# A change to a kernel

A Trainium2 kernel in raw Bass. Each change is traced through the code before it is run; then its result is given, and at the end why.

## The kernel

This version passes the check below. Parts that the changes do not touch are left out, as marked.

~~~python
from contextlib import ExitStack
import concourse.bass as bass
from concourse import mybir
ALU = mybir.AluOpType
ACT = mybir.ActivationFunctionType
AX = mybir.AxisListType
F32 = mybir.dt.float32
I32 = mybir.dt.int32
P = 128
# ... lines 10 to 16 stand in the diff
    GROUPS, _, FK, IMG2 = x_patches.shape
    SEQ = 2
    IMG = IMG2 // SEQ
    TXT = txt_t.shape[-1]
    T = 1 + IMG + TXT
    TOK = SEQ * T
    DM = out.shape[2]
    DC = DM // P
    DI = d_skip.shape[0] * d_skip.shape[1]
    CH = DI // P
    NQ = 4
    DQ = P // NQ
    J = P // DQ
    NI = a_log.shape[3]
    NS = NQ * NI
    UNITS = CH * NI
# ... lines 33 to 35 left out
    R = w_dt.shape[0]
    H = sw3.shape[0]
    BATCH = GROUPS * SEQ
    ROWS = BATCH * T
    XRING, SLOTS, HRING = 8, 2, 5
    LEAD = 4
# ... lines 42 to 52 stand in the diff
    out_rows = out.rearrange("b t d -> (b t) d")
    with ExitStack() as whole:
        def sem(name):
            return whole.enter_context(nc.semaphore(name))
        def sb_in(stack, name, shape, dt=F32):
            return stack.enter_context(nc.sbuf_tensor(name, shape, dt))
        psum = whole.enter_context(nc.psum_tensor("psum", [P, 8, 512], F32))
# ... lines 60 to 70 left out
        with ExitStack() as ctx:
            def sb(name, shape, dt=F32):
                return sb_in(ctx, name, shape, dt)
# ... lines 74 to 77 left out
            win = sb("win", [P, DC, 2 * DI])
# ... lines 79 to 96 left out
            ident = sb("ident", [P, P])
# ... lines 98 to 109 left out
            xs = sb("xs", [P, 2, CH, TOK])
            sz = sb("sz", [P, 2, CH, TOK])
# ... lines 112 to 118 stand in the diff
            xr = sb("xr", [P, XRING, J, TOK])
            y = sb("y", [P, 2, CH, TOK])
            h2 = sb("h2", [P, 2, SEQ, DM])
            plus = sb("plus", [P, T])
            st2 = sb("st2", [P, SEQ, 6])
# ... lines 124 to 128 left out
            gate = sb("gate", [P, TOK])
# ... lines 130 to 136 stand in the diff
            gb = sb("gb", [P, 1 + E])
# ... lines 138 to 150 left out
            best = sb("best", [P, MT])
# ... lines 152 to 162 stand in the diff
            eb3_rows = sb("eb3_rows", [E, 2, DM])
# ... lines 164 to 172 left out
            a1 = in_ring[:, 0:MT * E * H].rearrange("p (m e h) -> p m e h", m=MT, e=E)
            zt = in_ring[:, MT * E * H:(MT + 2) * E * H].rearrange("p (m e t) -> p m e t", m=2, e=E)
# ... lines 175 to 180 stand in the diff
            YB, AB, BB, CB = 4, 5, 6, 7
            def slot(k):
                lo = (k % SLOTS) * 1024
# ... lines 184 to 189 stand in the diff
                    return soft[:].rearrange("p c t -> p (c t)")[:, 0:SEQ * DM].rearrange("p (s d) -> p s d", s=SEQ)
# ... lines 191 to 229 left out
            const_pool = sem("const_pool")
# ... lines 231 to 267 left out
            scattered = sem("scattered")
# ... lines 269 to 275 stand in the diff
            GATE_STEPS = 17
# ... lines 277 to 291 left out
            z_mm = sem("z_mm")
# ... lines 293 to 296 left out
            b_in = sem("b_in")
# ... lines 298 to 304 left out
            delta_done = sem("delta_done")
# ... lines 306 to 311 stand in the diff
            c_dve = sem("c_dve")
            c_pool = sem("c_pool")
            red_mm = sem("red_mm")
            y_done = sem("y_done")
            h2_mm = sem("h2_mm")
            h2_ev = sem("h2_ev")
# ... lines 318 to 342 left out
            const_loads = [
# ... lines 344 to 347 left out
                (b3[:], sb3.partition_broadcast(P)), (lng[:], s_ln_g), (lnb[:], s_ln_b),
            ]
# ... lines 350 to 356 stand in the diff
            def need(e, semaphore, value):
                if not isinstance(value, int) or value > 0:
                    e.wait_ge(semaphore, value)
            def runs(g):
                return not isinstance(g, int) or 0 <= g < GROUPS
            def over_steps(e, body, first=None, ready=None, later=None, last=None):
                for i in range(-2, GROUPS + 1):
# ... lines 364 to 370 left out
                        later()
# ... lines 372 to 381 stand in the diff
                    def load_patches(g):
# ... lines 383 to 396 left out
                    def spread(rows, dst, half, done):
                        for q in range(NQ):
# ... lines 399 to 405 stand in the diff
# ... lines 406 to 413 left out
                    def rows_out(buf, p, lo, done):
                        for q in range(NQ):
# ... lines 416 to 426 stand in the diff
                            sp.wait_ge(u_done, 1 + half)
                            keep_u(0, half)
                            spread_delta(0, half)
# ... lines 430 to 435 stand in the diff
# ... lines 436 to 441 left out
                    def body(i):
# ... lines 443 to 450 left out
# ... lines 451 to 459 stand in the diff
# ... lines 460 to 488 left out
                    sp.wait_ge(const_pool, CONST_POOL)
                    for a in range(2):
# ... lines 491 to 496 stand in the diff
                        for dst, src in EW:
                            sp.dma_start(dst, src).then_inc(ew_in, 16)
                    def expert_biases():
# ... lines 500 to 505 stand in the diff
# ... lines 506 to 511 left out
                def _(pe):
# ... lines 513 to 530 left out
                    def center(g):
                        pe.wait_ge(img_done, g + 1)
                        pe.wait_ge(txt_in, 16 * SEQ * (g + 1))
                        for c in range(DC):
                            for k in range(DC):
                                mm = pe.matmul(pair(CB)[:, c], (cent_d if c == k else neg_mean)[:], h0[:, g % HRING, k],
                                               start=(k == 0), stop=(k == DC - 1))
                        mm.then_inc(cent_mm, 1)
                    def var(g):
                        pe.wait_ge(sq_done, g + 1)
                        for k in range(DC):
                            mm = pe.matmul(var_ps, mean_w[:], sq[:, k], start=(k == 0), stop=(k == DC - 1))
                        mm.then_inc(var_mm, 1)
                    def proj_x(g, p, half):
                        if half == 0:
                            pe.wait_ge(xh_done, g + 1)
                        elif runs(g - 4):
                            pe.wait_ge(x2t_ev, g - 3)
                        else:
                            need(pe, delta_done, 2 * g)
                        project(p, x_bank(half), 2 * half * P).then_inc(xi_mm, 1)
                    def convolve(g, half):
                        pe.wait_ge(xi_ev, 2 * g + 1 + half)
                        for c in range(2):
                            at = 2 * half + c
                            for t in range(TAPS):
                                mm = pe.matmul(conv_bank(half)[:, c].rearrange("p (s t) -> p s t", s=SEQ), conv_d[:, at, t],
                                               xi[:, at, :, t:t + T], start=(t == 0), stop=(t == TAPS - 1))
                        mm.then_inc(conv_mm, 1)
# ... lines 560 to 571 left out
                    def proj_bcdt(g, p):
                        if isinstance(g, int) and g == 0:
                            pe.wait_ge(const_in, CONST_IN)
                        pe.wait_ge(xs_done, 2 * g + 2)
                        for c in range(CH):
                            mm = pe.matmul(dbl_ps, wx[:, c], xs[:, p, c], start=(c == 0), stop=(c == CH - 1))
                        mm.then_inc(dbl_mm, 1)
# ... lines 579 to 589 left out
                    def reduce_states(i, k):
# ... lines 591 to 597 left out
                        for j in range(J):
# ... lines 599 to 604 stand in the diff
# ... lines 605 to 617 left out
                    def h2_turn(g):
# ... lines 619 to 626 left out
                        mm.then_inc(x2t_mm, 1)
                    def ffn_in(g):
                        pe.wait_ge(x2t_ev, g + 1)
                        if g < GROUPS - 2:
# ... lines 631 to 637 stand in the diff
                                               start=(k == 0), stop=(k == DC - 1))
                        mm.then_inc(f12_mm, 1)
                    def v_center(g):
                        pe.wait_ge(v_done, g + 1)
                        if runs(g + 3):
                            pe.wait_ge(sz_done, 2 * g + 7)
                        elif g == GROUPS - 3:
                            pe.wait_ge(h2_ev, GROUPS)
                        pe.matmul(vc_ps(g), cent_h[:], vv_of(g), start=True, stop=True).then_inc(vc_mm, 1)
                    def v_var(g):
                        pe.wait_ge(vsq_done, g + 1)
                        pe.matmul(vvar_ps(g), mean_w[:], vsq[:], start=True, stop=True).then_inc(vvar_mm, 1)
# ... lines 650 to 659 left out
                    def bias_rows():
                        pe.wait_ge(ew_in, EW_IN)
                        pe.wait_ge(pool_c, 4)
                        pe.wait_ge(sz_done, 2 * GROUPS)
                        for x in range(E):
                            mm = pe.matmul(psum[0:E, CB, 0:DM], selb_e[:, x], e3[:, x], start=(x == 0), stop=(x == E - 1))
                        mm.then_inc(eb3_mm, 1)
                    def before_first():
# ... lines 668 to 672 left out
                        var(1)
                        for half in range(2):
# ... lines 675 to 680 stand in the diff
                        out_proj(GROUPS - 1)
                        h2_turn(GROUPS - 2)
# ... lines 683 to 686 left out
                    def body(i):
                        p = i % 2
                        if i == -1:
                            return before_first()
                        if i == GROUPS:
                            return after_last()
                        for k in range(UNITS):
                            if i == GROUPS - 1 and k == 13:
# ... lines 695 to 700 stand in the diff
                                tokens(i + 2, 1)
                            if k == 1 and runs(i + 1):
                                proj_bcdt(i + 1, 1 - p)
                            if k == 2 and runs(i + 2):
                                center(i + 2)
                            if k == 3 and runs(i - 3):
                                ffn_out(i - 3)
                            if k == 3 and runs(i + 1):
                                proj_delta(i + 1)
                            if k == 7 and runs(i - 1):
                                out_proj(i - 1)
                            if k == 6 and runs(i - 2):
                                h2_turn(i - 2)
                            if k == 9 and runs(i - 2):
                                ffn_in(i - 2)
                            if k == 9 and runs(i + 2):
                                convolve(i + 2, 0)
                            if k == 13 and runs(i + 1):
                                proj_z(i + 1, 1 - p, 0)
                            if k == 13 and runs(i + 1):
                                proj_z(i + 1, 1 - p, 1)
                            if k == 12 and runs(i + 2):
                                convolve(i + 2, 1)
                            if k == 7 and runs(i + 2):
                                proj_x(i + 2, p, 0)
                            if k == 5 and runs(i + 2):
                                var(i + 2)
                            if k == 7 and runs(i + 2):
                                proj_x(i + 2, p, 1)
                            if k == 1 and runs(i - 3):
                                v_var(i - 3)
                    def idle_turns(n):
                        for _ in range(n):
                            pe.matmul(psum[:, YB, 0:P], mean_w[:], mean_w[:], start=True, stop=True)
                    def first():
                        pe.wait_ge(const_pool, CONST_POOL)
# ... lines 737 to 768 left out
                    def gates(m):
# ... lines 770 to 772 left out
                        for k in range(DC):
                            mm = pe.matmul(psum[:, CB, m * (1 + E):(m + 1) * (1 + E)], xmt[:, k, m], gw[:, k],
# ... lines 775 to 785 stand in the diff
                            for k in range(DC):
                                mm = pe.matmul(psum[:, 2 * j + half, :], xmt[:, k, m],
                                               (e1, e2)[j][:, k, half * 512:(half + 1) * 512],
                                               start=(k == 0), stop=(k == DC - 1))
                        mm.then_inc(h12_mm, 1)
# ... lines 791 to 844 left out
                def _(act):
                    def exps(i, p, k):
                        c, n, v = k // NI, k % NI, UNITS * i + k
                        if k == 0:
# ... lines 849 to 864 stand in the diff
                        nc.scalar.activation(xh[:, p], pair(CB), ACT.Copy).then_inc(cent_done, 1)
# ... lines 866 to 877 left out
                    def x_silu(g, p, half):
# ... lines 879 to 883 left out
                        ins.then_inc(xs_done, 1)
                    def z_silu(g, p, half):
                        act.wait_ge(z_mm, 2 * g + 1 + half)
                        need(act, y_done, CH // 2 * (g - 2) + half + 1)
                        nc.scalar.activation(sz[:, p, 2 * half:2 * half + 2], z_bank(half), ACT.Silu).then_inc(sz_done, 1)
# ... lines 889 to 894 stand in the diff
                        need(act, delta_done, 2 * g)
# ... lines 896 to 975 left out
                    def body(i):
# ... lines 977 to 981 left out
                        for k in range(UNITS):
                            if runs(i):
# ... lines 984 to 989 stand in the diff
# ... lines 990 to 1106 left out
                def _(dve):
# ... lines 1108 to 1121 stand in the diff
                                                cbc[:, p, k % NI].unsqueeze(1).to_broadcast([P, J, TOK]),
                                                ALU.mult).then_inc(c_dve, 1)
                    def y_out(g, p, half):
                        dve.wait_ge(red_mm, UNITS * g + 2 * NI * (half + 1))
                        need(dve, h2_mm, g - 1)
                        nc.vector.tensor_tensor(y[:, p, 2 * half:2 * half + 2], pair(YB), sz[:, p, 2 * half:2 * half + 2],
                                                ALU.mult).then_inc(y_done, 1)
# ... lines 1129 to 1149 left out
                    def delta_out(g):
                        dve.wait_ge(spl_done, g + 1)
                        need(dve, u_done, 2 * g)
                        for half in range(2):
                            dve.wait_ge(delta_out_s[half], 16 * (g + 2))
                        nc.vector.scalar_tensor_tensor(out=in_banks(delta), in0=dt_banks, scalar=0.0, in1=in_banks(soft),
                                                       op0=ALU.max, op1=ALU.add).then_inc(delta_done, 2)
# ... lines 1157 to 1161 left out
                    def ln2_ready(g):
                        dve.wait_ge(st2_done, g + 1)
                        need(dve, lv2_done, g)
                    def ln2_moments(g):
                        for s in range(SEQ):
# ... lines 1167 to 1175 stand in the diff
                        else:
                            ffn_free(dve, g)
                        nc.vector.scalar_tensor_tensor(out=vv_of(g), in0=f12_ps(g)[:, 1], scalar=b2[:, 0:1], in1=gate_of(g),
                                                       op0=ALU.add, op1=ALU.mult).then_inc(v_done, 1)
# ... lines 1180 to 1198 left out
                    def body(i):
# ... lines 1200 to 1202 left out
                            return before_first()
                        if i == GROUPS:
                            return after_last()
                        for k in range(UNITS):
                            if k == 1 and runs(i - 2):
# ... lines 1208 to 1233 stand in the diff
                        ins.then_inc(idx_step, 1)
                        dve.wait_ge(idx_step, count[0])
# ... lines 1236 to 1399 left out
                def _(pool):
# ... lines 1401 to 1418 stand in the diff
                                                cbc[:, p, k % NI].unsqueeze(1).to_broadcast([P, J, TOK]),
                                                ALU.mult).then_inc(c_pool, 1)
                    def u_out(g, p):
                        pool.wait_ge(delta_done, 2 * g + 2)
                        if g == 0:
                            pool.wait_ge(u_done, 1)
                            nc.gpsimd.tensor_tensor(u[:, 2:], delta[:, 2:], xs[:, p, 2:], ALU.mult).then_inc(u_done, 1)
# ... lines 1426 to 1431 stand in the diff
# ... lines 1432 to 1438 left out
                    def body(i):
                        p = i % 2
                        q = 1 - p
# ... lines 1442 to 1448 stand in the diff
# ... lines 1449 to 1453 left out
                    nc.gpsimd.memset(ident[:], 0.0).then_inc(const_pool, 1)
                    nc.gpsimd.memset(mean_w[:], 1.0 / DM).then_inc(const_pool, 1)
                    nc.gpsimd.memset(plus[:], 1.0).then_inc(const_pool, 1)
# ... lines 1457 to 1466 stand in the diff
                    pool.wait_ge(idx_step, IDX_STEPS)
                    pool.wait_ge(h2_out, 16 * GROUPS)
                    for m in range(MT):
                        nc.gpsimd.indirect_dma_start(out=hg[:, m], out_offset=None, in_=h2_scratch,
# ... lines 1471 to 1477 stand in the diff
# ... lines 1478 to 1506 left out
def kernel(**inputs):
# ... lines 1508 to 1514 left out
    B, C, HW, _ = a["x"].shape
    PATCH, SEQ = 16, 2
    S = HW // PATCH
    G = B // SEQ
    DM = a["tok_W"].shape[0]
    R = a["attn_W_dt"].shape[0]
    E, H, _ = a["ffn_ew1"].shape
# ... lines 1522 to 1526 left out
    NS = a["attn_A_log"].shape[1]
# ... lines 1528 to 1547 left out
    T = 1 + S * S + a["txt"].shape[1]
# ... lines 1549 to 1552 left out
~~~

## The check

Each version is built for the chip and then run in the instruction-level simulator with its race detector on. The run must end, and the outputs must be finite and agree with the reference within bounds. A version can fail by a data race, a semaphore race, a deadlock, NaN or inf, wrong values, a read of memory that it has not written, or a refusal by the build. The simulator fills memory that was never written with NaN and refuses most reads of bytes that still belong to an earlier tile. The race detector takes semaphore waits and drains, with what follows from them, as order. Queue order serves between TensorE's matmuls and transposes, except in the row-tile case below; on another engine it does not order a compute instruction's write after an earlier compute instruction's read, whatever the distance. It also counts as data races, when nothing orders them, two engines on one PSUM bank and 32-partition quadrant, reads included; two matmuls from different row tiles of one tiling mode into one bank and quadrant; and two Pool instructions in which different Q7 cores both read or both write the same 16 partitions, the cores being counted from each operand's start partition. A wait on an engine's compute instruction covers its earlier compute instructions. Most reads of SBUF or PSUM bytes last written under another tensor's name are refused, padding included.

## Change 1, to the kernel above

~~~diff
--- before.py
+++ after.py
@@ -10,7 +10,8 @@
 EPS = 1e-5
 BIG = 1e30
 A_TOP = -1e-26
-ON_POOL = (1, 3, 8, 10, 12, 14)
+TURNED = 0
+ON_POOL = ((2, 3, 4, 6, 8, 10, 11, 12, 14),)
 def fusion_kernel(nc, x_patches, txt_t, tok_w, tok_b, cls_t, pos_t, w_in, conv_w, conv_b, w_x, w_dt, b_dt,
                   a_log, d_skip, w_out, index_b, index_t, sw1, sb1, sw2, sb2, sw3, sb3, s_ln_g, s_ln_b,
                   gate_w, sg_b, eg_b, exp_bias, ew1, eb1, ew2, eb2, ew3, eb3, sel_ln_g, sel_ln_b, out):
@@ -42,11 +43,23 @@
     M = index_b.shape[0] * index_b.shape[1]
     MT = M // P
     E = gate_w.shape[2] - 1
-    ON_DVE = tuple(k for k in range(UNITS) if k not in ON_POOL)
-    N_DVE, N_POOL = len(ON_DVE), len(ON_POOL)
+    def on_pool(g):
+        return ON_POOL[g % len(ON_POOL)]
+    def pool_products(g, k):
+        return sum(len(on_pool(a)) for a in range(g)) + sum(x < k for x in on_pool(g))
+    def dve_products(g, k):
+        return UNITS * g + k - pool_products(g, k)
+    ALL_DVE = dve_products(GROUPS, 0)
+    MADE = NI - 1
+    def turned(k):
+        return k % NI == TURNED
+    def made(g, k):
+        return MADE * CH * g + MADE * (k // NI) + (k % NI) - (k % NI > TURNED)
+    ALL_MADE = made(GROUPS, 0)
     bc_scratch = nc.dram_tensor("bc_scratch", (2, 2 * NS, TOK), F32, kind="Internal").ap()
     u_scratch = nc.dram_tensor("u_scratch", (2, 2, J, DQ, 2 * TOK), F32, kind="Internal").ap()
     delta_scratch = nc.dram_tensor("delta_scratch", (2, 2, J, DQ, 2 * TOK), F32, kind="Internal").ap()
+    diag_scratch = nc.dram_tensor("diag_scratch", (2, T * (SEQ * NQ * T + 1)), F32, kind="Internal").ap()
     h2_scratch = nc.dram_tensor("h2_scratch", (ROWS, DM), F32, kind="Internal").ap()
     h2_groups = h2_scratch.rearrange("(g s t) d -> g t s d", s=SEQ, t=T)
     out_groups = out.rearrange("(g s) t d -> g t s d", s=SEQ)
@@ -112,7 +125,9 @@
             dbl = sb("dbl", [64, TOK])
             delta = sb("delta", [P, CH, TOK])
             u = sb("u", [P, CH, TOK])
-            bbc = sb("bbc", [P, 2, NI, TOK])
+            bbc = sb("bbc", [P, 2, MADE, TOK])
+            diag = sb("diag", [P, 2, SEQ, NQ, T])
+            ut = sb("ut", [P, CH, SEQ, P])
             cbc = sb("cbc", [P, 2, NI, TOK])
             delta4 = sb("delta4", [P, 2, J, 2, TOK])
             u4 = sb("u4", [P, 2, J, 2, TOK])
@@ -130,7 +145,6 @@
             vv = sb("vv", [P, TOK])
             vsq = sb("vsq", [P, TOK])
             ob = sb("ob", [P, SEQ, DM])
-            e1 = sb("e1", [P, DC, E * H])
             e2 = sb("e2", [P, DC, E * H])
             e3 = sb("e3", [P, E, DM])
             gw = sb("gw", [P, DC, 1 + E])
@@ -152,11 +166,11 @@
             hot = sb("hot", [P, MT, E])
             two = sb("two", [P, MT, 2])
             wts = sb("wts", [P, MT, 2])
-            est = sb("est", [P, MT, E, 6])
             emv = sb("emv", [P, MT, E, 2])
             eve = sb("eve", [P, MT, E])
             ers = sb("ers", [P, MT, E])
             ebs = sb("ebs", [P, MT, E])
+            e1 = win
             in_conv = conv_d[:].rearrange("p a b c -> p (a b c)")
             eb1b = in_conv[:, 0:E * H]
             eb2b = in_conv[:, E * H:2 * E * H]
@@ -175,6 +189,7 @@
             res = in_ring[:, (MT + 2) * E * H:(MT + 2) * E * H + MT * DM].rearrange("p (m d) -> p m d", m=MT)
             og = bbc[:].rearrange("p a n t -> p (a n t)")[:, 0:MT * DM].rearrange("p (m d) -> p m d", m=MT)
             xmt = cbc[:].rearrange("p a n t -> p (a n t)")[:, 0:DC * MT * P].rearrange("p (k m t) -> p k m t", k=DC, m=MT)
+            est = ut[:].rearrange("p c s t -> p (c s t)")[:, 0:MT * E * 6].rearrange("p (m e x) -> p m e x", m=MT, e=E)
             lnb_row = xr[:, 0, 3, 0:P]
             gw3 = xr[:, 1].rearrange("p j t -> p (j t)")[:, 0:DM]
             flat = psum[:].rearrange("p b t -> p (b t)")
@@ -184,6 +199,7 @@
                 return flat[:, lo:lo + UNIT]
             def pair(bank):
                 return psum[:, bank, 0:2 * TOK].rearrange("p (c t) -> p c t", c=2)
+            ut_ps = flat[0:T, 0:CH * SEQ * P].rearrange("p (c s d) -> p c s d", c=CH, s=SEQ)
             h2_ps = psum[0:T, AB, 0:SEQ * DM].rearrange("p (s d) -> p s d", s=SEQ)
             def h2_of(g):
                 if g == GROUPS - 1:
@@ -269,7 +285,7 @@
             GW = [(gw[:], gate_w), (gb[:, 0:1], sg_b.partition_broadcast(P)), (gb[:, 1:], eg_b.partition_broadcast(P)),
                   (xb[:], exp_bias.partition_broadcast(P)), (selg[:], sel_ln_g), (selb[:], sel_ln_b)]
             GW_IN = 16 * len(GW)
-            EW = [(e1[:], ew1), (e2[:], ew2), (e3[:], ew3)]
+            EW = [(e2[:], ew2), (e3[:], ew3)]
             EW_IN = 16 * len(EW)
             EB = [(eb1b, eb1.partition_broadcast(P)), (eb2b, eb2.partition_broadcast(P)), (eb3r, eb3)]
             EB_IN = 16 * len(EB)
@@ -306,6 +322,12 @@
             u_out_s = (sem("u_out_lo"), sem("u_out_hi"))
             delta_out_s = (sem("delta_out_lo"), sem("delta_out_hi"))
             u_done = sem("u_done")
+            ut_mm = sem("ut_mm")
+            ut_ev = sem("ut_ev")
+            diag_out = sem("diag_out")
+            diag_in = sem("diag_in")
+            bu_mm = sem("bu_mm")
+            e1_in = sem("e1_in")
             exp_done = sem("exp_done")
             dbu_done = sem("dbu_done")
             scan_done = sem("scan_done")
@@ -350,7 +372,8 @@
             TOKEN_IN = 16 * len(token_loads)
             CONV_IN = 16 * len(conv_loads)
             CONST_IN = 16 * len(const_loads)
-            CONST_POOL = 8
+            B_IN = 16 * NQ * (1 if TURNED in (0, NI - 1) else 2)
+            CONST_POOL = 9
             DVE_TOKENS = 3 + 2 * DC
             DVE_CONV = DVE_TOKENS + CH * TAPS
             CONST_DVE = DVE_CONV + 8 + CH
@@ -372,10 +395,17 @@
                     if i == GROUPS - 1 and last is not None:
                         last()
             def product_done(e, i, k):
-                if k in ON_POOL:
-                    e.wait_ge(c_pool, N_POOL * i + ON_POOL.index(k) + 1)
+                if k in on_pool(i):
+                    e.wait_ge(c_pool, pool_products(i, k) + 1)
                 else:
-                    e.wait_ge(c_dve, N_DVE * i + ON_DVE.index(k) + 1)
+                    e.wait_ge(c_dve, dve_products(i, k) + 1)
+            def slot_free(e, i, k):
+                back = (k - SLOTS) % UNITS
+                step = i if k >= SLOTS else i - 1
+                if step < 0 or back in on_pool(step):
+                    need(e, scan_done, UNITS * i + k - SLOTS + 1)
+                else:
+                    e.wait_ge(c_dve, dve_products(step, back) + 1)
             with nc.Block() as block:
                 @block.sync
                 def _(sp):
@@ -399,7 +429,7 @@
                             sp.dma_start(dst[q * DQ:(q + 1) * DQ, half].rearrange("p j c t -> p j (c t)"),
                                          rows.rearrange("j d x -> d j x")).then_inc(done[half], 16)
                     def half_free(g, half):
-                        need(sp, dbu_done, UNITS * (g - 1) + UNITS // 2 * (half + 1))
+                        need(sp, dbu_done, made(g - 1, UNITS // 2 * (half + 1)))
                         need(sp, exp_done, UNITS * (g - 1) + UNITS // 2 * (half + 1))
                     def spread_u(g, half):
                         sp.wait_ge(u_out_s[half], 16 * (g + 1))
@@ -416,11 +446,34 @@
                             rows = bc_scratch[p, lo + q * NI:lo + (q + 1) * NI].rearrange("n t -> (n t)")
                             sp.dma_start(buf[q * DQ:(q + 1) * DQ, p].rearrange("p n t -> p (n t)"),
                                          rows.partition_broadcast(DQ)).then_inc(done, 16)
+                    def b_rows_out(p):
+                        for q in range(NQ):
+                            for lo, hi, at in ((0, TURNED, 0), (TURNED + 1, NI, TURNED)):
+                                if lo < hi:
+                                    rows = bc_scratch[p, q * NI + lo:q * NI + hi].rearrange("n t -> (n t)")
+                                    sp.dma_start(bbc[q * DQ:(q + 1) * DQ, p, at:at + hi - lo].rearrange("p n t -> p (n t)"),
+                                                 rows.partition_broadcast(DQ)).then_inc(b_in, 16)
+                    def diag_flat(g):
+                        return diag_scratch[g % 2, 0:SEQ * NQ * T * T].rearrange("(t x) -> t x", t=T)
+                    def diag_keep(g):
+                        need(sp, diag_in, 16 * (g - 1))
+                        if g == 0:
+                            sp.wait_ge(diag_out, 32)
+                        lines = diag_scratch[g % 2].rearrange("(t x) -> t x", t=T)[:, 0:SEQ * NQ * T]
+                        spots = lines.rearrange("t (s q z) -> q s t z", s=SEQ, q=NQ)[:, :, :, 0]
+                        for s in range(SEQ):
+                            sp.dma_start(spots[:, s], dbl[TURNED:NS:NI, s * T:(s + 1) * T],
+                                         allow_slow_non_contiguous=True).then_inc(diag_out, 16)
+                    def diag_load(g):
+                        sp.wait_ge(diag_out, 16 * SEQ * (g + 2))
+                        need(sp, bu_mm, CH * (g - 1))
+                        sp.dma_start(diag[0:T, g % 2].rearrange("p s q t -> p (s q t)"), diag_flat(g)).then_inc(diag_in, 16)
                     def before_first():
                         sp.wait_ge(dbl_ev, 1)
                         sp.dma_start(bc_scratch[0], dbl[0:2 * NS, :]).then_inc(bc_out, 16)
+                        diag_keep(0)
                         sp.wait_ge(bc_out, 16)
-                        rows_out(bbc, 0, 0, b_in)
+                        b_rows_out(0)
                         for half in range(2):
                             sp.wait_ge(delta_done, 1 + half)
                             keep_delta(0, half)
@@ -430,6 +483,7 @@
                             spread_u(0, half)
                             if half == 0:
                                 rows_out(cbc, 0, NS, c_in)
+                                diag_load(0)
                         sp.wait_ge(tok_mm, 2)
                         load_patches(2)
                         sp.wait_ge(cent_mm, 2)
@@ -451,9 +505,11 @@
                         if runs(i + 1):
                             sp.wait_ge(dbl_ev, i + 2)
                             sp.dma_start(bc_scratch[p], dbl[0:2 * NS, :]).then_inc(bc_out, 16)
+                            diag_keep(i + 1)
                             sp.wait_ge(bc_out, 16 * (i + 2))
-                            rows_out(bbc, p, 0, b_in)
+                            b_rows_out(p)
                             rows_out(cbc, p, NS, c_in)
+                            diag_load(i + 1)
                         if runs(i - 3):
                             sp.wait_ge(o_done, i - 2)
                             sp.dma_start(out_groups[i - 3], ob[0:T]).then_inc(out_out, 16)
@@ -491,6 +547,7 @@
                         for half in range(2):
                             sp.dma_start(delta_scratch[a, half].rearrange("j d x -> (j d) x"),
                                          delta[:, 2 * half:2 * half + 2].rearrange("p c t -> p (c t)")).then_inc(delta_out_s[half], 16)
+                        sp.dma_start(diag_flat(a), diag[0:T, 0].rearrange("p s q t -> p (s q t)")).then_inc(diag_out, 16)
                     def experts():
                         for dst, src in GW:
                             sp.dma_start(dst, src).then_inc(gw_in, 16)
@@ -500,6 +557,8 @@
                         sp.wait_ge(conv_mm, 2 * GROUPS)
                         for dst, src in EB:
                             sp.dma_start(dst, src).then_inc(eb_in, 16)
+                        sp.wait_ge(z_mm, 2 * GROUPS)
+                        sp.dma_start(e1[:], ew1).then_inc(e1_in, 16)
                     over_steps(sp, body, None, None, experts, expert_biases)
                     sp.wait_ge(out_out, 16 * (GROUPS - 2))
                     for g in (GROUPS - 2, GROUPS - 1):
@@ -599,6 +658,29 @@
                             mm = pe.matmul(y_ps[j * DQ:(j + 1) * DQ], fold[:], xr[:, k % XRING, j],
                                            start=False, stop=(n == NI - 1))
                         mm.then_inc(red_mm, 1)
+                    def turn_u(g):
+                        pe.wait_ge(u_done, 2 * g + 2)
+                        slot_free(pe, g, TURNED)
+                        for c in range(CH):
+                            for s in range(SEQ):
+                                mm = pe.transpose(ut_ps[:, c, s], u[:, c, s * T:(s + 1) * T], ident[:])
+                        mm.then_inc(ut_mm, 1)
+                    def times_b(i, k):
+                        c = k // NI
+                        pe.wait_ge(ut_ev, i + 1)
+                        pe.wait_ge(diag_in, 16 * (i + 1))
+                        slot_free(pe, i, k)
+                        lo = (k % SLOTS) * 1024
+                        for j in range(J):
+                            for s in range(SEQ):
+                                a = lo + j * TOK + s * T
+                                cut = min(T, 512 - a % 512)
+                                for x, z in ((0, cut), (cut, T)):
+                                    for q in range(NQ):
+                                        if x < z:
+                                            mm = pe.matmul(flat[q * DQ:(q + 1) * DQ, a + x:a + z], ut[0:T, c, s, j * DQ:(j + 1) * DQ],
+                                                           diag[0:T, i % 2, s, q, x:z], start=True, stop=True)
+                        mm.then_inc(bu_mm, 1)
                     def out_proj(g):
                         pe.wait_ge(y_done, CH // 2 * (g + 1))
                         if runs(g + 2):
@@ -631,7 +713,7 @@
                             pe.wait_ge(h2_ev, g + 2)
                         else:
                             pe.wait_ge(scan_done, UNITS * GROUPS)
-                            pe.wait_ge(c_dve, N_DVE * GROUPS)
+                            pe.wait_ge(c_dve, ALL_DVE)
                         for a in range(2):
                             for k in range(DC):
                                 mm = pe.matmul(f12_ps(g)[:, a], w12[:, k, a * H:(a + 1) * H], x2t[:, k].rearrange("p s t -> p (s t)"),
@@ -675,6 +757,8 @@
                             proj_x(1, 1, half)
                         for half in range(2):
                             convolve(1, half)
+                        turn_u(0)
+                        times_b(0, TURNED)
                         for half in range(2):
                             proj_z(0, 0, half)
                     def after_last():
@@ -695,6 +779,16 @@
                                 bias_rows()
                             if runs(i):
                                 reduce_states(i, k)
+                            if k == 2 and runs(i):
+                                times_b(i, 4)
+                            if k == 6 and runs(i):
+                                times_b(i, 8)
+                            if k == 10 and runs(i):
+                                times_b(i, 12)
+                            if k == 13 and runs(i + 1):
+                                turn_u(i + 1)
+                            if k == 14 and runs(i + 1):
+                                times_b(i + 1, 0)
                             if k == 0 and runs(i - 3):
                                 v_center(i - 3)
                             if k == 0 and runs(i + 2):
@@ -775,11 +869,13 @@
                                            start=(k == 0), stop=(k == DC - 1))
                         mm.then_inc(gate_mm, 1)
                     def hidden(m, j):
+                        if m == 0 and j == 0:
+                            pe.wait_ge(e1_in, 16)
                         if m >= 1:
                             pe.wait_ge(a_done, 2 * m - 1 + j)
                         elif j == 0:
                             pe.wait_ge(scan_done, UNITS * GROUPS)
-                            pe.wait_ge(c_dve, N_DVE * GROUPS)
+                            pe.wait_ge(c_dve, ALL_DVE)
                         else:
                             pe.wait_ge(o_done, GROUPS)
                         for half in range(2):
@@ -849,16 +945,20 @@
                             act.wait_ge(delta_in[0], 16 * NQ * (i + 1))
                         if k == UNITS // 2:
                             act.wait_ge(delta_in[1], 16 * NQ * (i + 1))
-                        back = (k - SLOTS) % UNITS
-                        step = i if k >= SLOTS else i - 1
-                        if back in ON_POOL:
-                            need(act, scan_done, v - SLOTS + 1)
+                        if turned(k):
+                            need(act, red_mm, v - XRING + 1)
+                            to = xr[:, k % XRING].rearrange("p j t -> p (j t)")
                         else:
-                            need(act, c_dve, N_DVE * step + ON_DVE.index(back) + 1)
+                            slot_free(act, i, k)
+                            to = slot(k)
                         for j in range(J):
-                            ins = nc.scalar.activation(slot(k)[:, j * TOK:(j + 1) * TOK], delta4[:, c // 2, j, c % 2], ACT.Exp,
+                            ins = nc.scalar.activation(to[:, j * TOK:(j + 1) * TOK], delta4[:, c // 2, j, c % 2], ACT.Exp,
                                                        scale=a_neg[:, c, j, n:n + 1])
                         ins.then_inc(exp_done, 1)
+                    def ut_copy(g):
+                        act.wait_ge(ut_mm, g + 1)
+                        need(act, bu_mm, CH * g)
+                        nc.scalar.activation(ut[0:T], ut_ps, ACT.Copy).then_inc(ut_ev, 1)
                     def center_out(g, p):
                         act.wait_ge(cent_mm, g + 1)
                         need(act, z_mm, 2 * g - 2)
@@ -889,6 +989,7 @@
                     def dbl_copy(g):
                         act.wait_ge(dbl_mm, g + 1)
                         need(act, bc_out, 16 * g)
+                        need(act, diag_out, 16 * SEQ * (g + 1) if g else 0)
                         nc.scalar.activation(dbl[0:2 * NS + R, :], dbl_ps, ACT.Copy).then_inc(dbl_ev, 1)
                     def softplus_abs(g):
                         act.wait_ge(dt_mm, 2 * g + 2)
@@ -984,6 +1085,8 @@
                                 exps(i, p, k)
                             if k == WINDOW:
                                 window(i, p)
+                            if k == 0 and runs(i):
+                                ut_copy(i)
                             if k == 2 and runs(i - 3):
                                 v_square(i - 3)
                             if k == 5 and runs(i - 3):
@@ -1108,14 +1211,19 @@
                     def scan(i, k):
                         v = UNITS * i + k
                         dve.wait_ge(exp_done, v + 1)
-                        dve.wait_ge(dbu_done, v + 1)
                         x = xr[:, k % XRING].rearrange("p j t -> p (j t)")
-                        nc.vector.tensor_tensor_scan(x if k in ON_POOL else slot(k), slot(k), x, 0.0,
+                        decay, added = slot(k), x
+                        if turned(k):
+                            dve.wait_ge(bu_mm, CH * i + k // NI + 1)
+                            decay, added = x, slot(k)
+                        else:
+                            dve.wait_ge(dbu_done, made(i, k) + 1)
+                        nc.vector.tensor_tensor_scan(x if k in on_pool(i) else slot(k), decay, added, 0.0,
                                                      ALU.mult, ALU.add).then_inc(scan_done, 1)
                     def times_c(i, p, k):
-                        if k in ON_POOL:
+                        if k in on_pool(i):
                             return
-                        if k == ON_DVE[0]:
+                        if dve_products(i, k) == dve_products(i, 0):
                             dve.wait_ge(c_in, 16 * NQ * (i + 1))
                         dve.wait_ge(scan_done, UNITS * i + k + 1)
                         nc.vector.tensor_tensor(xr[:, k % XRING], slot(k).rearrange("p (j t) -> p j t", j=J),
@@ -1167,9 +1275,13 @@
                             ins = nc.vector.bn_aggr(mv2[0:T, s], st2[0:T, s])
                         ins.then_inc(mv2_done, 1)
                     def ffn_gate(g):
+                        ffn_first(g)
+                        ffn_second(g)
+                    def ffn_first(g):
                         dve.wait_ge(fs_done, g + 1)
                         nc.vector.scalar_tensor_tensor(out=gate_of(g), in0=f12_ps(g)[:, 0], scalar=b1[:, 0:1], in1=gate_of(g),
                                                        op0=ALU.add, op1=ALU.mult).then_inc(gate_done, 1)
+                    def ffn_second(g):
                         dve.wait_ge(gate_done, g + 1)
                         if g < GROUPS - 2:
                             need(dve, f3_mm, g)
@@ -1208,26 +1320,28 @@
                                 ln2_ready(i - 2)
                             if runs(i):
                                 scan(i, k)
+                            if k == 0 and runs(i - 2):
+                                ln2_moments(i - 2)
+                            if k == 1 and runs(i - 1):
+                                y_out(i - 1, q, 1)
                             if k == 3 and runs(i + 2):
                                 image_tokens(i + 2)
-                            if k == 1 and runs(i - 1):
-                                y_out(i - 1, q, 1)
+                            if k == 7 and runs(i + 1):
+                                delta_out(i + 1)
                             if k == 9 and runs(i + 2):
                                 normalize(i + 2, p)
-                            if k == 7 and runs(i + 1):
-                                delta_out(i + 1)
+                            if k == 11 and runs(i):
+                                y_out(i, p, 0)
+                            if k == 15 and runs(i - 2):
+                                ffn_first(i - 2)
                             if runs(i):
                                 times_c(i, p, k)
-                            if k == 0 and runs(i - 2):
-                                ln2_moments(i - 2)
-                            if k == 15 and runs(i - 2):
-                                ffn_gate(i - 2)
                             if k == 4 and runs(i - 3):
                                 v_norm(i - 3)
+                            if k == 15 and runs(i - 2):
+                                ffn_second(i - 2)
                             if k == 15 and runs(i - 1):
                                 ln2_stats(i - 1)
-                            if k == 10 and runs(i):
-                                y_out(i, p, 0)
                     count = [0]
                     def index(ins):
                         count[0] += 1
@@ -1401,18 +1515,20 @@
                     def dbu(i, p, k):
                         c, n, v = k // NI, k % NI, UNITS * i + k
                         if k == 0:
-                            pool.wait_ge(b_in, 16 * NQ * (i + 1))
+                            pool.wait_ge(b_in, B_IN * (i + 1))
                             pool.wait_ge(u_in[0], 16 * NQ * (i + 1))
                         if k == UNITS // 2:
                             pool.wait_ge(u_in[1], 16 * NQ * (i + 1))
                         if isinstance(i, int) and i == 0 and k == 0:
                             pool.wait_ge(const_pe, 1)
+                        if turned(k):
+                            return
                         need(pool, red_mm, v - XRING + 1)
                         nc.gpsimd.tensor_tensor(xr[:, k % XRING], u4[:, c // 2, :, c % 2],
-                                                bbc[:, p, n].unsqueeze(1).to_broadcast([P, J, TOK]),
+                                                bbc[:, p, n - (n > TURNED)].unsqueeze(1).to_broadcast([P, J, TOK]),
                                                 ALU.mult).then_inc(dbu_done, 1)
                     def times_c(i, p, k):
-                        if k == ON_POOL[0]:
+                        if k == on_pool(i)[0]:
                             pool.wait_ge(c_in, 16 * NQ * (i + 1))
                         pool.wait_ge(scan_done, UNITS * i + k + 1)
                         nc.gpsimd.tensor_tensor(xr[:, k % XRING], xr[:, k % XRING],
@@ -1426,6 +1542,7 @@
                             return
                         for half in range(2):
                             need(pool, u_out_s[half], 16 * g)
+                        pool.wait_ge(ut_mm, g)
                         nc.gpsimd.tensor_tensor(u[:], delta[:], xs[:, p], ALU.mult).then_inc(u_done, 2)
                     def expert_constants():
                         nc.gpsimd.memset(half_neg[:], -0.5).then_inc(pool_c, 1)
@@ -1442,7 +1559,7 @@
                         if i == 6:
                             expert_constants()
                         for k in range(UNITS):
-                            if runs(i) and k in ON_POOL:
+                            if runs(i) and k in on_pool(i):
                                 times_c(i, p, k)
                             if k + LEAD < UNITS:
                                 if runs(i):
@@ -1457,10 +1574,11 @@
                     nc.gpsimd.memset(delta[:], BIG).then_inc(const_pool, 1)
                     nc.gpsimd.memset(xi[:], 0.0).then_inc(const_pool, 1)
                     nc.gpsimd.memset(eps[:], EPS).then_inc(const_pool, 1)
-                    pool.wait_ge(const_pool, 6)
+                    nc.gpsimd.memset(diag[:, 0], 0.0).then_inc(const_pool, 1)
+                    pool.wait_ge(const_pool, 7)
                     nc.gpsimd.affine_select(out=ident[:], in_=ident[:], compare_op=ALU.not_equal, fill=1.0, base=0,
                                             pattern=[[-1, P]], channel_multiplier=1).then_inc(const_pool, 1)
-                    pool.wait_ge(const_pool, 7)
+                    pool.wait_ge(const_pool, 8)
                     nc.gpsimd.tensor_copy(plus[0:T], ident[0:T, 0:T]).then_inc(const_pool, 1)
                     over_steps(pool, body)
                     pool.wait_ge(exp_done, UNITS * GROUPS)
@@ -1471,7 +1589,7 @@
                                                      in_offset=bass.IndirectOffsetOnAxis(ap=row_i[:, m:m + 1], axis=0)
                                                      ).then_inc(hg_in[m], 16)
                     def shared_rows():
-                        pool.wait_ge(dbu_done, UNITS * GROUPS)
+                        pool.wait_ge(dbu_done, ALL_MADE)
                         pool.wait_ge(out_out, 16 * GROUPS)
                         for m in range(MT):
                             nc.gpsimd.indirect_dma_start(out=og[:, m], out_offset=None, in_=out_rows,
~~~

### Trace

1. Hunks in order.
 - Constants: `TURNED = 0`, and nine Pool units instead of six.
 - Helpers: `pool_products`, `dve_products`, `made`; DRAM `diag_scratch`.
 - SBUF: `bbc` shrinks to MADE = 3 rows, `diag` and `ut` are added, `e1` becomes `win`, and `est` becomes a view of `ut`.
 - PSUM: `ut_ps` covers columns 0:1024, banks 0 and 1.
 - Semaphores: `ut_mm`, `ut_ev`, `diag_out`, `diag_in`, `bu_mm`, `e1_in`. `CONST_POOL` is 9 and `B_IN` is new.
 - `slot_free`; SP diagonal traffic; a late `e1` load.
 - PE `turn_u` and `times_b`; ACT exps into `xr` for turned units, plus `ut_copy`.
 - DVE scan operands, `y_out` and the split `ffn_gate`; Pool skips turned `dbu` and gains one memset.

2. Counts. The printed `times_b(i, 4)`, `8` and `12` give NI = 4 and CH = 4, so UNITS = 16. `made(i,0)` = 12i, `made(i,1)` = 12i, `made(i,8)` = 12i+6 and `made(i,16)` = 12i+12. A scan of unit 1 waits for `dbu_done` 12i+1, its own product. `half_free(1, 0)` waits for 6, which covers units 1,2,3,5,6,7. DVE keeps 0,1,5,7,9,13,15, seven products, and Pool has nine. The first DVE unit 0 and first Pool unit 2 wait for `c_in`. Closed.

3. Does the diagonal land where it should? `lines` has rows of SEQ·NQ·T+1, so spot (q,s,t) is t(SEQ·NQ·T+1)+sNQT+qT. `diag_flat` reads that as row t, column (s,q,t). The largest spot is SEQ·NQ·T·T−1, inside the tensor. `dbl[TURNED:NS:NI]` takes rows 0,4,8,12, state 0 of each q. The partition step is in dim 0 only. The matmul gives sum over t' of u[jDQ+d,c,s,t']·diag[t',s,q,t], which is u·B on partition qDQ+d, the `u4` layout. The zeros multiply finite `ut`. Values close.

4. `diag_out`: two zeroing copies give 32, and `diag_keep(0)` waits for 32. Its two DMAs give 64, the value of `diag_load(0)`. Then `keep(1)` gives 96, the value of `load(1)`. Every wait is for a full total. `dbl_copy(1)` waits for 64, so `dbl` is not overwritten under keep(0). Scratch reuse has `need(sp, diag_in, 16 * (g - 1))`, and SBUF reuse has `bu_mm` CH(g−1), all of g−2.

5. Can `load(g+1)` help meet the wait for `load(g)`? `times_b(g,0)` stands at PE step g−1, k = 14, and waits for 16(g+1). `proj_bcdt(g+1)` follows at step g, k = 1, and SP needs its `dbl_ev` before `load(g+1)`. So load(g) is complete first. For g = 0, `times_b(0, TURNED)` is in `before_first`. No semaphore race.

6. B rows: TURNED = 0 leaves the range (1,4,0), four DMAs and `B_IN` = 64. `dbu` reads index n−1, in 0..2. All written before `b_in`.

7. Slot 0, middle step. Unit 14 is on Pool, so after `scan(i,14)` banks 0 and 1 are free: `slot_free(i+1,0)` waits for 16(i+1)−1 = 16i+15. `turn_u` writes there, `ut_copy` reads after `ut_mm`, and `times_b(i+1,0)` writes after `ut_ev`. Unit 0 is multiplied on DVE, and exps(2) waits for that `c_dve`. `times_b(4)` waits for scan(2) and exps(6) for scan(4); 8 and 12 repeat it. Each pair of engines on a bank is ordered, which the Trainium skill's PSUM page requires by bank and quadrant. At i = 0 the needs are −1 or 0 and fall away.

8. Matmul legality. Each 128-column transpose lies within a bank, and `cut` splits at 512. Both operands start at SBUF partition 0 and outputs at 32q, so these are column tiles with row position 0. Each is a whole group, with `start=True, stop=True`; a later start clears bits, not data, by the Trainium skill's PSUM page. Closed.

9. Scan operands. For turned units the decay is `xr` from ACT, guarded by `red_mm` v−7, and the input is PSUM. One PSUM tensor input only. `exp_done` and `bu_mm` CH·i+k//NI+1 cover the writers. Unit 4 goes into `xr` for Pool, unit 0 into the slot for DVE, and `scan_done` precedes both products.

10. `u` and `ut` reuse. Pool `u_out(g)` waits for `ut_mm` g, the transposes of g−1. `turn_u(0)` waits for `u_done` 2, both halves. `ut_copy` waits for `bu_mm` CH·g. `est` is written by DVE after scan(GROUPS−1,12), which waited for the final `bu_mm`. No tensor name changes under a read.

11. Does the PE stall for ever? At k = 13 `turn_u(i+1)` needs scan(i,14). exps(14) needs scan(12), whose `times_b` is at k = 10. dbu(14) needs `red_mm` 16i+7. At k = 14 the PE waits for `ut_copy(i+1)`, behind exps(i+1,0), which needs only `red_mm` 16i+9. Those links are satisfied. `y_out(i,p,0)` at k = 11 needs eight reductions; scan(8) has its matmul at k = 6, dbu(11) needs four, and scan(11) does not need `times_b(12)`. It closes too.

12. Could a silu lie between? `proj_z(0)` now follows `times_b(0, TURNED)`, which needs ACT step 0, and `ffn_first` now precedes product 15. If ACT called `z_silu(0)` before `ut_copy(0)`, that would be a cycle, and so would an `fs_done` producer behind exps(i+1,1). The call sites of `z_silu`, the contents of `window` and the value of `WINDOW` are left out. The printed lines show no cycle, but this is the least covered place.

13. Constants: six memsets plus `diag` make 7, `affine_select` makes 8 and the `plus` copy 9. SP waits for 9 before copying `diag[:,0]`, and PE `first` waits for 9 before using `ident`. The zeroing read ends before `diag_load(0)`, through 32 and 64.

14. `e1 = win`: SP waits for `z_mm` 2·GROUPS. The x projections stand earlier on PE and matmuls complete in program order by the Trainium skill's TensorE page. `hidden` waits for `e1_in` 16. `EW_IN` follows the shorter list. `og` needs MT·DM of 6·TOK, and the exact MT is not printed. The removed `e1` and the smaller `bbc` offset `diag` and `ut`, so growth is small.

15. Weighing. No certain fault stands in the printed lines. The riskiest new access is `turn_u` writing banks 0 and 1, closed by `slot_free(pe, g, TURNED)` and by `ut_ev`. The remaining risk is a deadlock through the unprinted silu positions in step 12. The forecast is a pass, with deadlock as the alternative.

Verdict before the run: it passes the check (chance of passing: 66 in 100).

### Result

The version failed with a data race.

~~~text
RaceCondition: Single-core race (core 0)
READ(st2) without proper synchronization with prior op WRITE(st2) which is DVE instruction #116, but this READ is only synchronized with DVE instructions through #115.
Prior Instruction I-19171 : DVE BNStats wait:S[h2_ev]>=1 out=[dt.float32@st2_set:[[12, 114], [1, 6]]] in=[dt.float32@h2_set:[[1024, 114], [1, 256]]] 
Current Instruction I-19176 : DVE BNStatsAggregate out=[dt.float32@mv2_set:[[4, 114], [1, 2]]] in=[dt.float32@st2_set:[[12, 114], [1, 6]]] 
~~~

## Trying a fix

The message sets a DVE `BNStatsAggregate`, which reads `st2`, against a DVE `BNStats`, instruction #116, which wrote it; the reader is synchronized only through #115. The `h2_ev` wait of at least 1 on the writer points to group 0.

`ln2_stats(0)` stands at step 1, `k == 15`, and `ln2_moments(0)` at step 2, `k == 0`, but `ln2_ready(0)`, which waits for `st2_done`, stands only at `k == 1`. Before the change DVE's `times_c` of unit 0 came first; its wait for `scan_done` covered every DVE instruction up to `scan(2, 0)`, the statistics included. The change put `ln2_moments` between the scan and that product, so no wait is left.

A repair needs a completion wait before the moments. Moving `ln2_ready` to `k == 0` supplies it and keeps the new interleaving; moving the moments back would lean again on unit 0 being a DVE product. The other moved calls print their own waits.

~~~diff
--- before.py
+++ after.py
@@ -1317,5 +1317,5 @@
                             return after_last()
                         for k in range(UNITS):
-                            if k == 1 and runs(i - 2):
+                            if k == 0 and runs(i - 2):
                                 ln2_ready(i - 2)
                             if runs(i):
~~~

`ln2_ready` now precedes `scan(i, 0)` and `ln2_moments` in the same step, so `st2_done` covers the statistics. Its other wait, `lv2_done` g, concerns the previous group, whose normalization likely ends in the step before, ahead of its `h2_turn`; a deadlock there is unlikely. No count or space changes. What remains is a second fault that this race hid, among the left-out silu positions or the products now moved to Pool. A pass is more likely than not. Chance of passing: 77 in 100.

The patched version passed the check.

The pass confirms that `st2` lacked a wait before `ln2_moments` and that the new orders close without deadlock in the check; the patched version was not run on a chip. The patch cures the fault and keeps the interleaving. It gives up a little freedom: `scan(i, 0)` now stands behind the waits for `st2_done` and `lv2_done`, though the scan itself needs neither. That the earlier normalization ends in time was a guess at left-out lines, which the pass supports. The printed lines show no other place to mend.

## Why change 1 failed

The deciding rule is the check's: "A wait on an engine's compute instruction covers its earlier compute instructions", while queue order alone does not count on DVE. Before the change, the `scan_done` wait inside `times_c` protected the read by accident.

On a chip stale data is unlikely. The Trainium skill's VectorE page says a same-engine read after write is unsafe unwaited, but that one intervening DVE op removed the staleness in its measured cases. Here a scan intervenes; BNStats was not among those cases.

The trace in hindsight. No step visited the moved `ln2_moments`. Step 1 reduced the DVE hunk to "scan operands, `y_out` and the split `ffn_gate`", which leaves out `ln2_moments`. It was tacitly assumed that moving a call on one engine needs no new wait. Writing out k = 0 in the order scan, moments, product, with `ln2_ready` still under k == 1 in the unchanged lines, would have shown the gap. Step 15's "No certain fault stands in the printed lines" was therefore false.

Step 11 says `exps(i+1,0)` "needs only `red_mm` 16i+9". The printed code also waits for `delta_in[0]`. That copy follows `delta_out(i + 1)` at k = 7, and no cycle results, but the "only" was false.

Step 12's deadlock worry did not come true: the patched version keeps `ffn_first` before product 15 and `times_b(0, TURNED)` ahead of `proj_z`, and it passed.

To carry over. When a call is moved on an engine other than TensorE, list the waits it passes, including those inside neighbouring calls for other data such as `scan_done` in `times_c`. Then find which wait still covers each earlier same-engine write of bytes that it reads or overwrites, and each earlier same-engine read of bytes that it overwrites.
